# A change to a kernel

A Trainium2 kernel in Tile for eight cores. Each change is traced through the code before it is run; then its result is given, and at the end why.

## The reference

~~~python
import numpy as np
import jax
import jax.numpy as jnp
def _softmax(x, axis=-1):
    return jax.nn.softmax(x, axis=axis)
def _gelu(x):
    return jax.nn.gelu(x, approximate=True)
def _silu(x):
    return jax.nn.silu(x)
def _sigmoid(x):
    return jax.nn.sigmoid(x)
def _layernorm(x, axis=-1, eps=1e-05):
    m = jnp.mean(x, axis=axis, keepdims=True)
    v = jnp.var(x, axis=axis, keepdims=True)
    return (x - m) / jnp.sqrt(v + eps)
def _scatter_add(tgt, idx, src, axis=0):
    return tgt.at[idx].add(src)
def _segment_sum(src, seg, n):
    return jax.ops.segment_sum(src, seg, n)
kernel_name = 'mk_adaln_ffn_d1_seqx_r4_936328'
def setup_float32(seed: int=0):
    np.random.seed(seed)
    _w = jnp.asarray
    def _rec_inputs():
        import jax
        import jax.numpy as jnp
        _rk = jax.random.key(0)
        x = -1.394e-06 + 0.9999 * jax.random.normal(jax.random.fold_in(_rk, 1), (16, 256, 512), jnp.float32)
        _lenS = 256 - jax.random.randint(jax.random.fold_in(_rk, 7), (16,), 0, max(1, 256 // 4) + 1, jnp.int32)
        _lenS2 = 256 - jax.random.randint(jax.random.fold_in(_rk, 8), (16,), 0, max(1, 256 // 4) + 1, jnp.int32)
        cond_2048 = -0.00499425 + 1.0058 * jax.random.normal(jax.random.fold_in(_rk, 11), (16, 512), jnp.float32)
        return (x, cond_2048)
    x, cond_2048 = _rec_inputs()
    def _L0_cond_setup():
        import jax, jax.numpy as jnp
        import numpy as np
        B, T, D = (16, 128, 512)
        key = jax.random.key(0)
        k0, k1, k2, k3 = jax.random.split(key, 4)
        scale = 1.0 / np.sqrt(D)
        return {'initial_state': jax.random.normal(k0, (B, D), jnp.float32), 'inputs': jax.random.normal(k1, (B, T, D), jnp.float32), 'W_ih': jax.random.normal(k2, (D, 3 * D), jnp.float32) * scale, 'W_hh': jax.random.normal(k3, (D, 3 * D), jnp.float32) * scale, 'b_ih': jnp.zeros((3 * D,), jnp.float32), 'b_hh': jnp.zeros((3 * D,), jnp.float32)}
    _L0_cond_all = _L0_cond_setup()
    _L0_cond_in = {k: v for k, v in _L0_cond_all.items() if k in ('W_ih', 'W_hh', 'b_ih', 'b_hh')}
    del _L0_cond_all
    def _L0_ffn_setup():
        import jax, jax.numpy as jnp
        import numpy as np
        TOP_K = 2
        key = jax.random.key(0)
        ks = jax.random.split(key, 5)
        B, T, D, E, H = (4, 512, 512, 8, 352)
        s = 1.0 / np.sqrt(D)
        sh = 1.0 / np.sqrt(H)
        return {'x': jax.random.normal(ks[0], (B, T, D), dtype=jnp.float32), 'Wg': jax.random.normal(ks[1], (E, D), dtype=jnp.float32) * s, 'W1': jax.random.normal(ks[2], (E, H, D), dtype=jnp.float32) * s, 'W2': jax.random.normal(ks[3], (E, H, D), dtype=jnp.float32) * s, 'W3': jax.random.normal(ks[4], (E, D, H), dtype=jnp.float32) * sh}
    _L0_ffn_all = _L0_ffn_setup()
    _L0_ffn_in = {k: v for k, v in _L0_ffn_all.items() if k in ('Wg', 'W1', 'W2', 'W3')}
    del _L0_ffn_all
    return {'x': x, 'cond_2048': cond_2048, 'L0_cond_W_ih': _L0_cond_in['W_ih'], 'L0_cond_W_hh': _L0_cond_in['W_hh'], 'L0_cond_b_ih': _L0_cond_in['b_ih'], 'L0_cond_b_hh': _L0_cond_in['b_hh'], 'L0_ffn_Wg': _L0_ffn_in['Wg'], 'L0_ffn_W1': _L0_ffn_in['W1'], 'L0_ffn_W2': _L0_ffn_in['W2'], 'L0_ffn_W3': _L0_ffn_in['W3']}
def reference_float32(x, cond_2048, L0_cond_W_ih, L0_cond_W_hh, L0_cond_b_ih, L0_cond_b_hh, L0_ffn_Wg, L0_ffn_W1, L0_ffn_W2, L0_ffn_W3):
    import jax
    import jax.numpy as jnp
    def _L0_cond_ref(initial_state, inputs, W_ih, W_hh, b_ih, b_hh):
        import jax, jax.numpy as jnp
        import numpy as np
        B, T, D = (16, 128, 512)
        def cell(h, x):
            gi = x @ W_ih + b_ih
            gh = h @ W_hh + b_hh
            i_r, i_z, i_n = jnp.split(gi, 3, axis=-1)
            h_r, h_z, h_n = jnp.split(gh, 3, axis=-1)
            r = jax.nn.sigmoid(i_r + h_r)
            z = jax.nn.sigmoid(i_z + h_z)
            n = jnp.tanh(i_n + r * h_n)
            h_new = (1.0 - z) * n + z * h
            return (h_new, h_new)
        xs = jnp.swapaxes(inputs, 0, 1)
        _, hs = jax.lax.scan(cell, initial_state, xs)
        return jnp.swapaxes(hs, 0, 1)
    def _L0_ffn_ref(x, Wg, W1, W2, W3):
        import jax, jax.numpy as jnp
        import numpy as np
        TOP_K = 2
        E = Wg.shape[0]
        scores = jnp.einsum('btd,ed->bte', x, Wg)
        topk_s, topk_i = jax.lax.top_k(scores, TOP_K)
        probs = jax.nn.softmax(topk_s, axis=-1)
        onehot = (topk_i[..., None] == jnp.arange(E)).astype(x.dtype)
        w = jnp.einsum('btk,btke->bte', probs, onehot)
        y = jnp.zeros_like(x)
        for e in range(E):
            h = jax.nn.silu(jnp.einsum('btd,hd->bth', x, W1[e])) * jnp.einsum('btd,hd->bth', x, W2[e])
            y = y + w[..., e:e + 1] * jnp.einsum('bth,dh->btd', h, W3[e])
        return y
    x = x + _L0_ffn_ref(_L0_cond_ref(cond_2048, x, L0_cond_W_ih, L0_cond_W_hh, L0_cond_b_ih, L0_cond_b_hh), L0_ffn_Wg, L0_ffn_W1, L0_ffn_W2, L0_ffn_W3)
    return x
_drawn_inputs = setup_float32
def setup_float32(seed=0):
    import zlib
    import numpy as np
    out = dict(_drawn_inputs(seed))
    spreads = {'L0_cond_b_ih': (0.0, 0.1), 'L0_cond_b_hh': (0.0, 0.323)}
    factors = {'cond_2048': 3.616}
    for name, (base, spread) in spreads.items():
        noise = np.random.default_rng([zlib.crc32(name.encode()), seed]).standard_normal(out[name].shape)
        drawn = base * np.exp(spread * noise) if base else spread * noise
        out[name] = jnp.asarray(drawn.astype(out[name].dtype))
    for name, factor in factors.items():
        out[name] = (out[name] * factor).astype(out[name].dtype)
    return out
def setup_inputs():
    return {k: jnp.asarray(v).astype(jnp.bfloat16) for k, v in setup_float32(0).items()}
def reference(**inputs):
    out = reference_float32(**{k: v.astype(jnp.float32) for k, v in inputs.items()})
    return jax.tree.map(lambda v: v.astype(jnp.bfloat16), out)
~~~

## The kernel

This version passes the check below. Parts that the changes do not touch are left out, as marked.

~~~python
import concourse.bass as bass
import concourse.tile as tile
from concourse import mybir
from concourse.libnrt import PhysicalAddress, get_dma_mask_from_physical, logical_to_physical_core_id
from concourse.masks import make_identity
ACT = mybir.ActivationFunctionType
OP = mybir.AluOpType
F32 = mybir.dt.float32
BF = mybir.dt.bfloat16
L = 8
C = 32
NB = 2
NC = NB * C
PASSES = 3
M = L // 2
RING = 8
CAP = 256
TOL = 2.0 ** -14
def input_shard_spec():
    ax = ("core_a", "core_b", "hbm")
    return {"x": (ax, None, None), "cond_2048": (ax, None)}
def kernel(tc: tile.TileContext, ins: dict, outs: list) -> None:
# ... lines 23 to 28 left out
    NT = 24
    with tc.sbuf_pool(name="const", bufs=1) as cp, tc.sbuf_pool(name="work", bufs=2) as wp:
# ... lines 31 to 34 left out
        stage = cp.tile([128, 128], BF, name="stage")
# ... lines 36 to 40 left out
        xt = w3p.tile([128, 4, 512], BF, name="xt")
# ... lines 42 to 44 left out
        wih_s = w3p.tile([128, 4, 1536], BF, name="wih_s")
        whh_s = w3p.tile([128, 4, 1536], BF, name="whh_s")
# ... lines 47 to 51 left out
        def late(i):
            tc.add_manual_dep(i.ins, last.ins.name, mybir.DependencyInfo(mybir.DependencyClass.Sync, mybir.DependencyReason.DATA), reason="recurrent weights first")
        w1t = cp.tile([128, 4, 2848], BF, name="w1t")
        w2t = cp.tile([128, 4, 2848], BF, name="w2t")
        nc.gpsimd.memset(w1t[:, :, 2816:2848], 0.0)
        nc.gpsimd.memset(w2t[:, :, 2816:2848], 0.0)
        w3t = cp.tile([128, NT, 512], BF, name="w3t")
# ... lines 59 to 65 left out
        for k in range(4):
            t = w3s.tile([128, 8, 384], BF, name="w3n")
# ... lines 68 to 71 left out
        xres = cp.tile([128, 4, 512], BF, name="xres")
        xv = x[:, :, :].rearrange("b (c l) d -> (b c) l d", l=L)
        for lo in range(2):
            late(nc.sync.dma_start(out=xres[lo * 64:(lo + 1) * 64, :, :], in_=xv[:, lo:L:2, :]))
        ident = cp.tile([128, 128], BF, name="ident")
        make_identity(nc, ident[:])
        ones = cp.tile([128, 1], BF, name="ones")
        nc.vector.memset(ones[:], 1.0)
        iota8 = cp.tile([128, 8], F32, name="iota8")
        nc.gpsimd.iota(iota8[:], pattern=[[1, 8]], base=0, channel_multiplier=0,
                       allow_small_or_imprecise_dtypes=True)
        iota8e = cp.tile([128, 8], F32, name="iota8e")
        nc.gpsimd.iota(iota8e[:], pattern=[[CAP, 8]], base=0, channel_multiplier=0,
                       allow_small_or_imprecise_dtypes=True)
        iotac = cp.tile([128, 128], BF, name="iotac")
        nc.gpsimd.iota(iotac[:], pattern=[[1, 128]], base=0, channel_multiplier=0,
                       allow_small_or_imprecise_dtypes=True)
        iota16 = cp.tile([128, 128], BF, name="iota16")
        nc.gpsimd.iota(iota16[:], pattern=[[0, 8], [1, 16]], base=0, channel_multiplier=0,
                       allow_small_or_imprecise_dtypes=True)
        tok2 = cp.tile([128, 2], F32, name="tok2")
        nc.gpsimd.iota(tok2[:], pattern=[[256, 2]], base=0, channel_multiplier=2,
                       allow_small_or_imprecise_dtypes=True)
        allone = cp.tile([128, 128], BF, name="allone")
        nc.gpsimd.memset(allone[:], 1.0)
        before = cp.tile([128, 128], BF, name="before")
        nc.gpsimd.affine_select(out=before[:], in_=allone[:], compare_op=OP.is_gt, fill=0.0, base=0,
                                pattern=[[1, 128]], channel_multiplier=-1)
        pcol = cp.tile([128, 8], F32, name="pcol")
# ... lines 101 to 105 left out
        mod16 = cp.tile([128, 8, 16], F32, name="mod16")
        prow = cp.tile([128, 8, 16], F32, name="prow")
        nc.gpsimd.iota(mod16[:], pattern=[[0, 8], [1, 16]], base=0, channel_multiplier=0,
                       allow_small_or_imprecise_dtypes=True)
        pmod = cp.tile([128, 1], F32, name="pmod")
        nc.gpsimd.iota(pmod[:], pattern=[[0, 1]], base=0, channel_multiplier=1,
                       allow_small_or_imprecise_dtypes=True)
        pdiv = cp.tile([128, 8], F32, name="pdiv")
        psum16 = cp.tile([128, 1], F32, name="psum16")
        nc.vector.tensor_tensor(out=pdiv[:], in0=pcol[:], in1=iota8[:], op=OP.mult)
        nc.vector.tensor_reduce(out=psum16[:], in_=pdiv[:], axis=mybir.AxisListType.X, op=OP.add)
        nc.vector.scalar_tensor_tensor(out=pmod[:], in0=psum16[:], scalar=-16.0, in1=pmod[:], op0=OP.mult, op1=OP.add)
        nc.vector.tensor_scalar(out=prow[:], in0=mod16[:], scalar1=pmod[:], scalar2=None, op0=OP.is_equal)
        neg1 = cp.tile([128, 1], BF, name="neg1")
        nc.vector.memset(neg1[:], -1.0)
        hs4 = cp.tile([128, 512, 4], BF, name="hs4")
        hgr = [cp.tile([128, CAP + 1, 4], BF, name=f"hg{i}") for i in range(RING)]
        gidx = [cp.tile([128, 129], mybir.dt.uint16, name=f"gidx{i}") for i in range(2)]
        for t in gidx:
            nc.gpsimd.memset(t[:, 128:129], 0)
        pr = cp.tile([128, 2, 4], F32, name="pr")
        cidx = cp.tile([128, 4, 2, 8], mybir.dt.uint16, name="cidx")
        cnt = cp.tile([1, 18], mybir.dt.int32, name="cnt")
        mx = cp.tile([128, 4, 8], F32, name="mx")
        ix = cp.tile([128, 4, 8], mybir.dt.uint32, name="ix")
        s_all = [cp.tile([128, CAP], BF, name=f"s{i}") for i in range(3)]
        for t in s_all:
            nc.gpsimd.memset(t[:], 0.0)
        yv = [cp.tile([128, CAP, 8, 4], BF, name=f"yv{i}") for i in range(2)]
        for t in yv:
            nc.gpsimd.memset(t[:], 0.0)
        fin = cp.tile([128, 4, NB, C], BF, name="fin")
        hsx = [cp.tile([128, 4, NB, 34], BF, name=f"hsx{i}") for i in range(2)]
        for i in range(2):
            nc.vector.memset(hsx[i][:], 0.0)
        ha = cp.tile([128, 2, L, NC], BF, name="ha")
        hb = cp.tile([128, 2, L, NC], BF, name="hb")
        hh = [ha, hb]
        brz = cp.tile([128, 12], F32, name="brz")
        bhn = cp.tile([128, 4, NC], BF, name="bhn")
        wgt = cp.tile([128, 4, 8], BF, name="wgt")
        gi = w3p.tile([128, 12, L, NC], BF, name="gi")
        with tc.psum_pool(name="ps0", bufs=1) as ps0, tc.psum_pool(name="ps1", bufs=4) as ps1:
            stp = ps0.tile([128, 128], BF, name="stp")
# ... lines 150 to 157 left out
            for m in range(12):
                g = ps1.tile([128, 512], F32, name="g")
# ... lines 160 to 163 left out
                if m % 2:
                    nc.vector.tensor_scalar(out=gi[:, m], in0=src, scalar1=brz[:, m:m + 1], scalar2=None, op0=OP.add)
                else:
                    nc.scalar.activation(out=gi[:, m], in_=src, func=ACT.Identity, bias=brz[:, m:m + 1])
        def hs(k):
            return hh[k // 2][:, k % 2].rearrange("p l n -> p (l n)")
        pxg = tc.psum_pool(name="psx", bufs=1)
        px = pxg.__enter__()
        sm = px.tile([128, 512], F32, name="sm")
        lists = px.tile([128, 512], F32, name="lists")
        tht = lists[:].bitcast(BF).rearrange("p (c d) -> p c d", c=2)
        bank = [px.tile([128, 512], F32, name=f"bank{i}") for i in range(6)]
        for t in bank[0:3]:
            nc.vector.memset(t[:, CAP:2 * CAP], 0.0)
        gate = {(g, X): bank[i][:, 0:2 * NC].rearrange("p (m n) -> p m n", m=2)
                for i, (g, X) in enumerate((g, X) for g in "rnz" for X in range(2))}
        def score(j):
            cols = slice((j + 2) % 4 * 128, (j + 2) % 4 * 128 + 128)
            sc = sm[:, j * 8:(j + 1) * 8]
            for k in range(4):
                nc.tensor.matmul(sc, lhsT=hs(k)[:, cols], rhs=wgt[:, k, :], start=(k == 0), stop=(k == 3), skip_group_check=True)
            scs = wp.tile([128, 8], F32, name="scs")
            nc.vector.tensor_copy(out=scs[:], in_=sc)
            nc.vector.max(out=mx[:, j, :], in_=scs[:])
            nc.vector.max_index(out=ix[:, j, :], in_max=mx[:, j, :], in_values=scs[:])
        def spread(j, engs):
            for X in range(2):
                src = hh[X][:, :, (2 * j + M) % L:(2 * j + M) % L + 2, :].rearrange("p k l n -> p k (l n)")
                dst = hs4[:, j * 128:(j + 1) * 128, 2 * X:2 * X + 2].rearrange("p n k -> p k n")
                if engs[X] is nc.scalar:
                    nc.scalar.copy(out=dst, in_=src)
                else:
                    engs[X].tensor_copy(out=dst, in_=src)
        rt = {}
        def route1(hf, ve):
            js = slice(2 * hf, 2 * hf + 2)
            ixf = wp.tile([128, 2, 2], F32, name="ixf")
            ve.tensor_copy(out=ixf[:], in_=ix[:, js, 0:2].rearrange("p j c -> p c j"))
            oc = wp.tile([128, 2, 2, 8], F32, name="oc")
            nc.vector.tensor_tensor(out=oc[:].rearrange("p c j e -> p (c j) e"),
                             in0=ixf[:].rearrange("p c j -> p (c j)").unsqueeze(2).to_broadcast([128, 4, 8]),
                             in1=iota8[:].unsqueeze(1).to_broadcast([128, 4, 8]), op=OP.is_equal)
            oo = wp.tile([128, 2, 8], BF, name="oo")
            ve.tensor_tensor(out=oo[:], in0=oc[:, 0], in1=oc[:, 1], op=OP.add)
            rt[hf] = oc, oo
        def route2(hf, ve):
            js = slice(2 * hf, 2 * hf + 2)
            oc, oo = rt[hf]
            rp = sm[:, 32 + hf * 16:48 + hf * 16].rearrange("p (j e) -> p j e", e=8)
            nc.tensor.matmul(rp, lhsT=before[:], rhs=oo[:], start=True, stop=False, skip_group_check=True)
            nc.tensor.matmul(rp[:, 1, :], lhsT=allone[:], rhs=oo[:, 0, :], start=False, stop=True, skip_group_check=True)
            tot = sm[0:1, 64 + hf * 8:72 + hf * 8]
            for q in range(2):
                nc.tensor.matmul(tot, lhsT=ones[:], rhs=oo[:, q, :], start=(q == 0), stop=(q == 1), skip_group_check=True)
            at = wp.tile([128, 2, 8], F32, name="at")
            nc.vector.tensor_tensor(out=at[:], in0=rp, in1=iota8e[:].unsqueeze(1).to_broadcast([128, 2, 8]), op=OP.add)
            sl = wp.tile([128, 2, 2, 8], F32, name="sl")
            nc.vector.tensor_tensor(out=sl[:].rearrange("p c j e -> p c (j e)"), in0=oc[:].rearrange("p c j e -> p c (j e)"),
                             in1=at[:].rearrange("p j e -> p (j e)").unsqueeze(1).to_broadcast([128, 2, 16]), op=OP.mult)
            so = wp.tile([128, 2, 2], F32, name="so")
            nc.vector.tensor_reduce(out=so[:].rearrange("p j c -> p c j"), in_=sl[:], axis=mybir.AxisListType.X, op=OP.add)
            sof = so[:].rearrange("p j c -> p (j c)")
            hi0 = wp.tile([128, 4], F32, name="hi0")
            hi = wp.tile([128, 4], F32, name="hi")
            lo = wp.tile([128, 4], F32, name="lo")
            nc.vector.tensor_scalar(out=hi0[:], in0=sof, scalar1=1.0 / 16, scalar2=-15.0 / 32, op0=OP.mult, op1=OP.add)
            nc.vector.tensor_scalar(out=hi0[:], in0=hi0[:], scalar1=1.5 * 2.0 ** 23, scalar2=None, op0=OP.add)
            nc.vector.tensor_scalar(out=hi[:], in0=hi0[:], scalar1=-1.5 * 2.0 ** 23, scalar2=None, op0=OP.add)
            nc.vector.scalar_tensor_tensor(out=lo[:], in0=hi[:], scalar=-16.0, in1=sof, op0=OP.mult, op1=OP.add)
            rt[hf] = hi, lo, so, sof, tot
        def route2b(hf, ve):
            hi, lo, so, sof, tot = rt[hf]
            lh = wp.tile([128, 4, 128], BF, name="lh")
            hh_ = wp.tile([128, 4, 128], BF, name="hh_")
            for q in range(4):
                nc.vector.tensor_scalar(out=lh[:, q, :], in0=iota16[:], scalar1=lo[:, q:q + 1], scalar2=None, op0=OP.is_equal)
                nc.vector.tensor_scalar(out=hh_[:, q, :], in0=iotac[:], scalar1=hi[:, q:q + 1], scalar2=tok2[:, q // 2:q // 2 + 1],
                                 op0=OP.is_equal, op1=OP.mult)
            nc.vector.tensor_scalar(out=cnt[:, hf * 8:hf * 8 + 8], in0=tot, scalar1=1.0, scalar2=None, op0=OP.max)
            nc.vector.tensor_reduce(out=cnt[:, 16 + hf:17 + hf], in_=cnt[:, hf * 8:hf * 8 + 8], axis=mybir.AxisListType.X, op=OP.max)
            rt[hf] = hi, lo, so, sof, lh, hh_
        def route3(hf, ve):
            js = slice(2 * hf, 2 * hf + 2)
            hi, lo, so, sof, lh, hh_ = rt[hf]
            gl = lists[:, hf * 128:hf * 128 + 128]
            for q in range(4):
                nc.tensor.matmul(gl, lhsT=lh[:, q, :], rhs=hh_[:, q, :],
                                 start=(q == 0), stop=(q == 3), skip_group_check=True)
            nc.vector.tensor_copy(out=gidx[hf][:, 0:128], in_=gl)
        def route4(hf, ve):
            js = slice(2 * hf, 2 * hf + 2)
            hi, lo, so, sof, lh, hh_ = rt[hf]
            ef = wp.tile([128, 2, 2], F32, name="ef")
            ve.tensor_scalar(out=ef[:], in0=ix[:, js, 0:2], scalar1=1.0 - 8.0 * CAP, scalar2=None, op0=OP.mult)
            yo = wp.tile([128, 4], F32, name="yo")
            nc.vector.scalar_tensor_tensor(out=yo[:], in0=sof, scalar=8.0, in1=ef[:].rearrange("p j c -> p (j c)"), op0=OP.mult, op1=OP.add)
            sb = wp.tile([128, 4, 8], F32, name="sb")
            nc.vector.scalar_tensor_tensor(out=sb[:], in0=yo[:].unsqueeze(2).to_broadcast([128, 4, 8]),
                                    scalar=2.0, in1=pcol[:].unsqueeze(1).to_broadcast([128, 4, 8]),
                                    op0=OP.mult, op1=OP.mult)
            lst = sm[:, 80 + hf * 32:112 + hf * 32]
            nc.tensor.matmul(lst, lhsT=prow[:].rearrange("p a b -> p (a b)"), rhs=sb[:].rearrange("p a b -> p (a b)"),
                             start=True, stop=True, skip_group_check=True)
            nc.vector.tensor_copy(out=cidx[:, js].rearrange("p j c s -> p (j c s)"), in_=lst)
            dm = wp.tile([128, 2], F32, name="dm")
            ve.tensor_tensor(out=dm[:], in0=mx[:, js, 0], in1=mx[:, js, 1], op=OP.subtract)
            th = wp.tile([128, 2], F32, name="th")
            nc.scalar.activation(out=th[:], in_=dm[:], func=ACT.Tanh, scale=0.5)
            for c in range(2):
                ve.tensor_scalar(out=pr[:, c, js], in0=th[:], scalar1=0.5 - c, scalar2=0.5, op0=OP.mult, op1=OP.add)
        def gather(i):
            hf, e = divmod(i, 8)
            nc.gpsimd.indirect_copy(out=hgr[i % RING][:].rearrange("p n k -> p (n k)").bitcast(F32).rearrange("p (n k) -> p n k", k=2),
                                    data=hs4[:, hf * 256:hf * 256 + 256, :].rearrange("p n k -> p (n k)").bitcast(F32).rearrange("p (n k) -> p n k", k=2),
                                    idxs=gidx[hf][:, e * 16:e * 16 + 17], i_know_this_is_slow=True)
        why = "a count of at most CAP tokens, at least one after the max with 1"
        pn = [nc.tensor.shape_register(i) for i in range(16)]
        pg = [nc.tensor.shape_register(16 + i) for i in range(16)]
        an = [nc.scalar.shape_register(i) for i in range(16)]
        a2 = [nc.scalar.shape_register(16 + i) for i in range(8)]
        ay = [nc.scalar.shape_register(24 + i) for i in range(8)]
        cv = {}
        def counts(hf):
            _, v = nc.values_load_multi_w_load_instructions(
                cnt[0:1, hf * 8:hf * 8 + 8], engines=[mybir.EngineType.PE, mybir.EngineType.Activation], min_val=1, max_val=CAP,
                skip_runtime_bounds_check_because=why)
            nc.tensor.move_shape(pn[hf * 8:hf * 8 + 4], [[(1, c)] for c in v[0:4]])
            nc.tensor.move_shape(pg[hf * 8:hf * 8 + 4], [[(4, c)] for c in v[0:4]])
            nc.tensor.move_shape(pn[hf * 8 + 4:hf * 8 + 8], [[(1, c)] for c in v[4:8]])
            nc.tensor.move_shape(pg[hf * 8 + 4:hf * 8 + 8], [[(4, c)] for c in v[4:8]])
            for q in range(0, 8, 4):
                nc.scalar.move_shape(an[hf * 8 + q:hf * 8 + q + 4], [[(1, c)] for c in v[q:q + 4]])
            cv[hf] = v
        def counts2(hf):
            v = cv[hf]
            for q in range(0, 8, 4):
                nc.scalar.move_shape(a2[q:q + 4], [[(1, c), (CAP, 2)] for c in v[q:q + 4]])
                nc.scalar.move_shape(ay[q:q + 4], [[(32, c), (1, 2)] for c in v[q:q + 4]])
        if True:
            def one_step(prev, cur, l):
                with tc.manual_schedule(engines={mybir.EngineType.PE, mybir.EngineType.Activation, mybir.EngineType.DVE}):
                    step(prev, cur, l)
            def step(prev, cur, l):
                def hk(k):
                    if l == 0:
                        return prev[:, k, :, 1:33]
                    return hh[k // 2][:, k % 2, l - 1, :]
                def hold(X):
                    if l == 0:
                        return prev[:, 2 * X:2 * X + 2, :, 1:33]
                    return hh[X][:, :, l - 1, :].rearrange("p k (b c) -> p k b c", b=NB)
                def hnew(X):
                    if cur is fin:
                        return fin[:, 2 * X:2 * X + 2, :, :]
                    if l < L - 1:
                        return hh[X][:, :, l, :].rearrange("p k (b c) -> p k b c", b=NB)
                    return cur[:, 2 * X:2 * X + 2, :, 2:34]
                cell(hk, hold, hnew, lambda m: gi[:, m:m + 2, l, :])
            def cell(hk, hold, hnew, gin):
                ps = gate
                def inject(gname, X):
                    m0 = {"r": 0, "z": 4, "n": 8}[gname]
                    src = bhn[:, 2 * X:2 * X + 2, :] if gname == "n" else gin(m0 + 2 * X)
                    nc.tensor.matmul(ps[gname, X], lhsT=ident[:], rhs=src, start=True, stop=False, skip_group_check=True)
                def mm(gname, X, ks):
                    m0 = {"r": 0, "z": 4, "n": 8}[gname] + 2 * X
                    for mi in range(2):
                        for k in ks:
                            nc.tensor.matmul(ps[gname, X][:, mi, :],
                                             lhsT=whh_s[:, k, (m0 + mi) * 128:(m0 + mi + 1) * 128],
                                             rhs=hk(k), start=False, stop=False, skip_group_check=True)
                KA, KB, KK = (0, 1), (2, 3), (0, 1, 2, 3)
# ... lines 336 to 353 left out
                T = {}
                for X in range(2):
                    for nm in ("r", "z", "zc", "u", "n", "v", "w"):
                        T[nm, X] = wp.tile([128, 2, NC], BF, name=f"{nm}{X}")
                def sig(g, X, scale=1.0, dst=None):
                    nc.scalar.activation(out=T[dst or g, X][:], in_=ps[g, X], func=ACT.Sigmoid, scale=scale)
                def tanh(X):
                    nc.scalar.activation(out=T["n", X][:], in_=T["u", X][:], func=ACT.Tanh)
                def f4(a):
                    return a.rearrange("p k (b c) -> p k b c", b=NB)
                def umul(X):
                    nc.vector.tensor_tensor(out=T["u", X][:], in0=ps["n", X], in1=T["r", X][:], op=OP.mult)
                def uadd(X):
                    nc.vector.tensor_tensor(out=T["u", X][:], in0=T["u", X][:], in1=gin(8 + 2 * X), op=OP.add)
                def vmul(X):
                    nc.vector.tensor_tensor(out=f4(T["v", X][:]), in0=f4(T["z", X][:]), in1=hold(X), op=OP.mult)
                def wmul(X):
                    nc.vector.tensor_tensor(out=T["w", X][:], in0=T["zc", X][:], in1=T["n", X][:], op=OP.mult)
                def hadd(X):
                    nc.vector.tensor_tensor(out=hnew(X), in0=f4(T["v", X][:]), in1=f4(T["w", X][:]), op=OP.add)
# ... lines 374 to 391 left out
            def ends():
                for X in range(2):
                    nc.gpsimd.tensor_copy(out=hh[X][:, :, L - 1, :].rearrange("p k (b c) -> p k b c", b=NB),
                                          in_=hsx[0][:, 2 * X:2 * X + 2, :, 2:34])
            def differ(e0, e1, n):
                d = wp.tile([128, 4, NB, C], BF, name="d")
                d2 = wp.tile([128, 4, NB, C], BF, name="d2")
                q2 = wp.tile([128, 4, NB, C], BF, name="q2")
                chk = sm[0:1, 144:144 + n * NB].rearrange("p (b c) -> p b c", b=NB)
                for X in range(2):
                    ks = slice(2 * X, 2 * X + 2)
                    nc.vector.tensor_tensor(out=d[:, ks, :, 0:n], in0=e1(X), in1=e0(X), op=OP.subtract)
                    nc.vector.tensor_tensor(out=d2[:, ks, :, 0:n], in0=d[:, ks, :, 0:n], in1=d[:, ks, :, 0:n], op=OP.mult)
                    for k in range(2):
                        nc.scalar.activation(out=q2[:, 2 * X + k, :, 0:n], in_=e1(X)[:, k], func=ACT.Square, scale=TOL ** 0.5)
                for k in range(4):
                    nc.tensor.matmul(chk, lhsT=ones[:], rhs=d2[:, k, :, 0:n], start=(k == 0), stop=False, skip_group_check=True)
                    nc.tensor.matmul(chk, lhsT=neg1[:], rhs=q2[:, k, :, 0:n], start=False, stop=(k == 3), skip_group_check=True)
                cm = wp.tile([1, 1], F32, name="cm")
                nc.vector.tensor_reduce(out=cm[:], in_=chk, axis=mybir.AxisListType.XY, op=OP.max)
                nc.vector.tensor_scalar(out=ci[:], in0=cm[:], scalar1=0.0, scalar2=None, op0=OP.is_gt)
            warm = cp.tile([128, 1], F32, name="warm")
            nc.vector.memset(warm[:], 0.0)
            ci = cp.tile([1, 1], mybir.dt.int32, name="ci")
# ... lines 416 to 470 left out
        for X in range(2):
            nc.vector.tensor_copy(out=hh[X][:, :, M - 1, :].rearrange("p k (b c) -> p k b c", b=NB), in_=fin[:, 2 * X:2 * X + 2])
        w3sg.__exit__(None, None, None)
        w3g.__exit__(None, None, None)
        evg = tc.sbuf_pool(name="moe", bufs=1, reuse_waits="tile")
        evp = evg.__enter__()
        wq = tc.sbuf_pool(name="moew", bufs=3, reuse_waits="tile")
        mp = wq.__enter__()
        every = [evp.tile([128, 8, 512], BF, name=f"every{j}") for j in range(4)]
        if True:
            ccg = tc.collective(replica_groups=[list(range(8))], shared_outs=[t[:] for t in every], sems=4)
            cc = ccg.__enter__()
            ov = out[:, :, :].rearrange("(r b) (c l) d -> (b c) r l d", r=8, l=L)
            def send(j):
                for arm in tc.SwitchCoreId([mybir.EngineType.Pool, mybir.EngineType.SP], n=256):
                    rank = arm.logical % 8
                    first = arm.logical - rank
                    phys = [logical_to_physical_core_id(first + r, arm.pa.node_id) for r in range(8)]
                    if rank:
                        to = PhysicalAddress.from_phys(phys[0])
                        cc.remote_dma(every[j][:, rank, :], every[j][:, 0, :], remote_sem=cc.sems[j], local_sem=None,
                                      pid=to.pnc, routing_id=to.rid,
                                      dma_engine_mask=get_dma_mask_from_physical(arm.pa.phys, phys[0]))
                    else:
                        if j == 0:
                            cc.wait_entry_barrier(synchronizes=[every[0][:]])
                        got = sum(bin(get_dma_mask_from_physical(p, phys[0])).count("1") for p in phys[1:])
                        cc.wait_inc(cc.sems[j], got, acquire=[every[j][:]])
                        for lo in range(2):
                            nc.sync.dma_start(out=ov[:, :, (2 * j + M) % L + lo, :], in_=every[j][lo * 64:(lo + 1) * 64, :, :])
            hg, gs = {}, {}
            abt = [t[:].rearrange("p (w n) -> p w n", w=2) for t in bank[0:3]]
            gyt = [t[:].rearrange("p (w n) -> p w n", w=2) for t in bank[3:6]]
            turnc = [0]
            def gy():
                turnc[0] += 1
                return gyt[turnc[0] % 3]
            def up(i):
                hf, e = divmod(i, 8)
                gs[i] = mp.tile([128, 3, CAP], BF, name="gs")
                for t, h0 in enumerate((0, 128, 256)):
                    ab = abt[t]
                    for w, wt in enumerate((w1t, w2t)):
                        for k in range(4):
                            nc.tensor.matmul(ab[:, w, :].shape_from_register(pn[i]),
                                             lhsT=wt[:, k, e * 352 + h0:e * 352 + h0 + 128],
                                             rhs=hgr[i % RING][:, 0:CAP, k].shape_from_register(pg[i]),
                                             start=(k == 0), stop=(k == 3), skip_group_check=True)
                    st = s_all[t]
                    nc.scalar.activation(out=st[:, :].shape_from_register(an[i]),
                                         in_=ab[:, 0, :].shape_from_register(an[i]), func=ACT.Silu)
                    nc.vector.tensor_tensor(out=gs[i][:, t, :], in0=ab[:, 1, :], in1=st[:, :], op=OP.mult)
            def down(i):
                hf, e = divmod(i, 8)
                for m2 in range(2):
                    y = gy()
                    for mi in range(2):
                        m = 2 * m2 + mi
                        for t, h0 in enumerate((0, 128, 256)):
                            nc.tensor.matmul(y[:, mi, :].shape_from_register(pn[i]),
                                             lhsT=w3t[:, e * 3 + t, m * 128:(m + 1) * 128],
                                             rhs=gs[i][:, t, :].shape_from_register(pn[i]),
                                             start=(t == 0), stop=(t == 2), skip_group_check=True)
                    nc.scalar.activation(
                        out=yv[hf][:, :, e, 2 * m2:2 * m2 + 2].rearrange("p s k -> p k s").shape_from_register(ay[e]),
                        in_=y.shape_from_register(a2[e]), func=ACT.Copy)
            gts, tts = {}, {}
            def pick(hf):
                gt = mp.tile([128, 2, 2, 128, 4], BF, name="gt")
                gts[hf] = gt
                def read(n):
                    nc.gpsimd.indirect_copy(out=gt[:].rearrange("p a c n k -> p (a c n) k").bitcast(F32),
                                            data=yv[hf][:, 0:n].rearrange("p s e k -> p (s e) k").bitcast(F32),
                                            idxs=cidx[:, 2 * hf:2 * hf + 2].rearrange("p j c s -> p (j c s)"),
                                            i_know_this_is_slow=True)
                top = nc.values_load(cnt[0:1, 16 + hf:17 + hf], engines=[mybir.EngineType.Pool], min_val=1, max_val=CAP)
                with tc.If(top > 88) as cmp:
                    read(CAP)
                with cmp.Else():
                    read(88)
            def turn(j, tt):
                tts[j] = tt
                for c in range(2):
                    for k in range(4):
                        nc.tensor.transpose(tts[j][:, c, k * 128:(k + 1) * 128], gts[j // 2][:, j % 2, c, :, k], ident[:])
            def finish(j):
                tt = tts[j]
                a0 = mp.tile([128, 512], BF, name="a0")
                a1 = mp.tile([128, 512], BF, name="a1")
                nc.scalar.activation(out=a1[:], in_=tt[:, 1, :], func=ACT.Copy, scale=pr[:, 1, j:j + 1])
                nc.vector.scalar_tensor_tensor(out=a0[:], in0=tt[:, 0, :], scalar=pr[:, 0, j:j + 1], in1=xres[:, (j + 2) % 4, :],
                                               op0=OP.mult, op1=OP.add)
                nc.vector.tensor_tensor(out=every[j][:, 0, :], in0=a0[:], in1=a1[:], op=OP.add)
                send(j)
            for i in range(4, 8):
                gather(i)
            for i in range(17):
                if i < 16:
                    up(i)
                if i >= 1:
                    down(i - 1)
                if i == 0:
                    score(3)
                    spread(3, (nc.scalar, nc.vector))
                    route1(1, nc.vector)
                    route2(1, nc.vector)
                    route2b(1, nc.vector)
                if i == 1:
                    route3(1, nc.vector)
                if i == 2:
                    route4(1, nc.vector)
                    for q in range(8, 11):
                        gather(q)
                if 2 < i < 8:
                    gather(i + 8)
                if i == 6:
                    counts(1)
                if i == 8:
                    counts2(1)
                if i == 12:
                    pick(0)
                if i in (14, 15):
                    turn(i - 14, tht)
                    finish(i - 14)
            pick(1)
            tail = bank[3][:].bitcast(BF).rearrange("p (c d) -> p c d", c=2)
            turn(2, tht)
            turn(3, tail)
            finish(2)
            finish(3)
            ccg.__exit__(None, None, None)
        pxg.__exit__(None, None, None)
        wq.__exit__(None, None, None)
        evg.__exit__(None, None, None)
~~~

## The check

Each version is built for the chip and then run in the instruction-level simulator with its race detector on. The run must end, and the outputs must be finite and agree with the reference within bounds. A version can fail by a data race, a semaphore race, a deadlock, NaN or inf, wrong values, a read of memory that it has not written, or a refusal by the build. The simulator fills memory that was never written with NaN and refuses most reads of bytes that still belong to an earlier tile. Tile gives a tile its slot at its first write; tiles of one tag take their slots in the order in which the code first writes them, while other ready work may be reordered; a deadlock over slots is found when the kernel is built.

## Change 1, to the kernel above

~~~diff
--- before.py
+++ after.py
@@ -14,6 +14,7 @@
 PASSES = 3
 M = L // 2
 RING = 8
+EA = 5
 CAP = 256
 TOL = 2.0 ** -14
 def input_shard_spec():
@@ -124,16 +125,19 @@
         for t in gidx:
             nc.gpsimd.memset(t[:, 128:129], 0)
         pr = cp.tile([128, 2, 4], F32, name="pr")
-        cidx = cp.tile([128, 4, 2, 8], mybir.dt.uint16, name="cidx")
-        cnt = cp.tile([1, 18], mybir.dt.int32, name="cnt")
+        cidx = [cp.tile([128, 2, 2, 8], mybir.dt.uint16, name=f"cidx{i}") for i in range(3)]
+        cnt = cp.tile([1, 16], mybir.dt.int32, name="cnt")
         mx = cp.tile([128, 4, 8], F32, name="mx")
         ix = cp.tile([128, 4, 8], mybir.dt.uint32, name="ix")
         s_all = [cp.tile([128, CAP], BF, name=f"s{i}") for i in range(3)]
         for t in s_all:
             nc.gpsimd.memset(t[:], 0.0)
-        yv = [cp.tile([128, CAP, 8, 4], BF, name=f"yv{i}") for i in range(2)]
+        parts = [(0, 0, 8), (1, 0, EA), (1, EA, 8)]
+        yv = [cp.tile([128, 1 + CAP * (e1 - e0), 4], BF, name=f"yv{i}") for i, (_, e0, e1) in enumerate(parts)]
         for t in yv:
             nc.gpsimd.memset(t[:], 0.0)
+        negid = cp.tile([128, 128], BF, name="negid")
+        nc.vector.tensor_scalar(out=negid[:], in0=ident[:], scalar1=-1.0, scalar2=None, op0=OP.mult)
         fin = cp.tile([128, 4, NB, C], BF, name="fin")
         hsx = [cp.tile([128, 4, NB, 34], BF, name=f"hsx{i}") for i in range(2)]
         for i in range(2):
@@ -171,7 +175,6 @@
         px = pxg.__enter__()
         sm = px.tile([128, 512], F32, name="sm")
         lists = px.tile([128, 512], F32, name="lists")
-        tht = lists[:].bitcast(BF).rearrange("p (c d) -> p c d", c=2)
         bank = [px.tile([128, 512], F32, name=f"bank{i}") for i in range(6)]
         for t in bank[0:3]:
             nc.vector.memset(t[:, CAP:2 * CAP], 0.0)
@@ -240,7 +243,6 @@
                 nc.vector.tensor_scalar(out=hh_[:, q, :], in0=iotac[:], scalar1=hi[:, q:q + 1], scalar2=tok2[:, q // 2:q // 2 + 1],
                                  op0=OP.is_equal, op1=OP.mult)
             nc.vector.tensor_scalar(out=cnt[:, hf * 8:hf * 8 + 8], in0=tot, scalar1=1.0, scalar2=None, op0=OP.max)
-            nc.vector.tensor_reduce(out=cnt[:, 16 + hf:17 + hf], in_=cnt[:, hf * 8:hf * 8 + 8], axis=mybir.AxisListType.X, op=OP.max)
             rt[hf] = hi, lo, so, sof, lh, hh_
         def route3(hf, ve):
             js = slice(2 * hf, 2 * hf + 2)
@@ -253,24 +255,30 @@
         def route4(hf, ve):
             js = slice(2 * hf, 2 * hf + 2)
             hi, lo, so, sof, lh, hh_ = rt[hf]
-            ef = wp.tile([128, 2, 2], F32, name="ef")
-            ve.tensor_scalar(out=ef[:], in0=ix[:, js, 0:2], scalar1=1.0 - 8.0 * CAP, scalar2=None, op0=OP.mult)
-            yo = wp.tile([128, 4], F32, name="yo")
-            nc.vector.scalar_tensor_tensor(out=yo[:], in0=sof, scalar=8.0, in1=ef[:].rearrange("p j c -> p (j c)"), op0=OP.mult, op1=OP.add)
-            sb = wp.tile([128, 4, 8], F32, name="sb")
-            nc.vector.scalar_tensor_tensor(out=sb[:], in0=yo[:].unsqueeze(2).to_broadcast([128, 4, 8]),
-                                    scalar=2.0, in1=pcol[:].unsqueeze(1).to_broadcast([128, 4, 8]),
-                                    op0=OP.mult, op1=OP.mult)
-            lst = sm[:, 80 + hf * 32:112 + hf * 32]
-            nc.tensor.matmul(lst, lhsT=prow[:].rearrange("p a b -> p (a b)"), rhs=sb[:].rearrange("p a b -> p (a b)"),
-                             start=True, stop=True, skip_group_check=True)
-            nc.vector.tensor_copy(out=cidx[:, js].rearrange("p j c s -> p (j c s)"), in_=lst)
+            for w, (h, e0, e1) in enumerate(parts):
+                if h != hf:
+                    continue
+                yo = wp.tile([128, 4], F32, name="yo")
+                ve.tensor_scalar(out=yo[:], in0=sof, scalar1=1.0 - CAP * e0, scalar2=None, op0=OP.add)
+                if e1 - e0 < 8:
+                    inside = wp.tile([128, 4], F32, name="inside")
+                    nc.vector.tensor_scalar(out=inside[:], in0=sof, scalar1=CAP * (e0 or e1) - 0.5, scalar2=None,
+                                            op0=OP.is_gt if e0 else OP.is_lt)
+                    ve.tensor_tensor(out=yo[:], in0=yo[:], in1=inside[:], op=OP.mult)
+                sb = wp.tile([128, 4, 8], F32, name="sb")
+                nc.vector.scalar_tensor_tensor(out=sb[:], in0=yo[:].unsqueeze(2).to_broadcast([128, 4, 8]),
+                                               scalar=2.0, in1=pcol[:].unsqueeze(1).to_broadcast([128, 4, 8]),
+                                               op0=OP.mult, op1=OP.mult)
+                lst = sm[:, 80 + w * 32:112 + w * 32]
+                nc.tensor.matmul(lst, lhsT=prow[:].rearrange("p a b -> p (a b)"), rhs=sb[:].rearrange("p a b -> p (a b)"),
+                                 start=True, stop=True, skip_group_check=True)
+                nc.vector.tensor_copy(out=cidx[w][:].rearrange("p j c s -> p (j c s)"), in_=lst)
             dm = wp.tile([128, 2], F32, name="dm")
-            ve.tensor_tensor(out=dm[:], in0=mx[:, js, 0], in1=mx[:, js, 1], op=OP.subtract)
+            ve.tensor_tensor(out=dm[:], in0=mx[:, js, 1], in1=mx[:, js, 0], op=OP.subtract)
             th = wp.tile([128, 2], F32, name="th")
             nc.scalar.activation(out=th[:], in_=dm[:], func=ACT.Tanh, scale=0.5)
             for c in range(2):
-                ve.tensor_scalar(out=pr[:, c, js], in0=th[:], scalar1=0.5 - c, scalar2=0.5, op0=OP.mult, op1=OP.add)
+                ve.tensor_scalar(out=pr[:, c, js], in0=th[:], scalar1=c - 0.5, scalar2=0.5, op0=OP.mult, op1=OP.add)
         def gather(i):
             hf, e = divmod(i, 8)
             nc.gpsimd.indirect_copy(out=hgr[i % RING][:].rearrange("p n k -> p (n k)").bitcast(F32).rearrange("p (n k) -> p n k", k=2),
@@ -298,7 +306,7 @@
             v = cv[hf]
             for q in range(0, 8, 4):
                 nc.scalar.move_shape(a2[q:q + 4], [[(1, c), (CAP, 2)] for c in v[q:q + 4]])
-                nc.scalar.move_shape(ay[q:q + 4], [[(32, c), (1, 2)] for c in v[q:q + 4]])
+                nc.scalar.move_shape(ay[q:q + 4], [[(4, c), (1, 2)] for c in v[q:q + 4]])
         if True:
             def one_step(prev, cur, l):
                 with tc.manual_schedule(engines={mybir.EngineType.PE, mybir.EngineType.Activation, mybir.EngineType.DVE}):
@@ -397,7 +405,7 @@
                 d = wp.tile([128, 4, NB, C], BF, name="d")
                 d2 = wp.tile([128, 4, NB, C], BF, name="d2")
                 q2 = wp.tile([128, 4, NB, C], BF, name="q2")
-                chk = sm[0:1, 144:144 + n * NB].rearrange("p (b c) -> p b c", b=NB)
+                chk = sm[0:1, 256:256 + n * NB].rearrange("p (b c) -> p b c", b=NB)
                 for X in range(2):
                     ks = slice(2 * X, 2 * X + 2)
                     nc.vector.tensor_tensor(out=d[:, ks, :, 0:n], in0=e1(X), in1=e0(X), op=OP.subtract)
@@ -481,23 +489,24 @@
             ccg = tc.collective(replica_groups=[list(range(8))], shared_outs=[t[:] for t in every], sems=4)
             cc = ccg.__enter__()
             ov = out[:, :, :].rearrange("(r b) (c l) d -> (b c) r l d", r=8, l=L)
-            def send(j):
+            def send(js):
                 for arm in tc.SwitchCoreId([mybir.EngineType.Pool, mybir.EngineType.SP], n=256):
                     rank = arm.logical % 8
                     first = arm.logical - rank
                     phys = [logical_to_physical_core_id(first + r, arm.pa.node_id) for r in range(8)]
-                    if rank:
-                        to = PhysicalAddress.from_phys(phys[0])
-                        cc.remote_dma(every[j][:, rank, :], every[j][:, 0, :], remote_sem=cc.sems[j], local_sem=None,
-                                      pid=to.pnc, routing_id=to.rid,
-                                      dma_engine_mask=get_dma_mask_from_physical(arm.pa.phys, phys[0]))
-                    else:
-                        if j == 0:
-                            cc.wait_entry_barrier(synchronizes=[every[0][:]])
-                        got = sum(bin(get_dma_mask_from_physical(p, phys[0])).count("1") for p in phys[1:])
-                        cc.wait_inc(cc.sems[j], got, acquire=[every[j][:]])
-                        for lo in range(2):
-                            nc.sync.dma_start(out=ov[:, :, (2 * j + M) % L + lo, :], in_=every[j][lo * 64:(lo + 1) * 64, :, :])
+                    for j in js:
+                        if rank:
+                            to = PhysicalAddress.from_phys(phys[0])
+                            cc.remote_dma(every[j][:, rank, :], every[j][:, 0, :], remote_sem=cc.sems[j], local_sem=None,
+                                          pid=to.pnc, routing_id=to.rid,
+                                          dma_engine_mask=get_dma_mask_from_physical(arm.pa.phys, phys[0]))
+                        else:
+                            if j == 0:
+                                cc.wait_entry_barrier(synchronizes=[every[0][:]])
+                            got = sum(bin(get_dma_mask_from_physical(p, phys[0])).count("1") for p in phys[1:])
+                            cc.wait_inc(cc.sems[j], got, acquire=[every[j][:]])
+                            for lo in range(2):
+                                nc.sync.dma_start(out=ov[:, :, (2 * j + M) % L + lo, :], in_=every[j][lo * 64:(lo + 1) * 64, :, :])
             hg, gs = {}, {}
             abt = [t[:].rearrange("p (w n) -> p w n", w=2) for t in bank[0:3]]
             gyt = [t[:].rearrange("p (w n) -> p w n", w=2) for t in bank[3:6]]
@@ -505,6 +514,9 @@
             def gy():
                 turnc[0] += 1
                 return gyt[turnc[0] % 3]
+            def place(hf, e):
+                w, e0 = [(w, e0) for w, (h, e0, e1) in enumerate(parts) if h == hf and e0 <= e < e1][0]
+                return yv[w][:, 1 + (e - e0) * CAP:1 + (e - e0 + 1) * CAP]
             def up(i):
                 hf, e = divmod(i, 8)
                 gs[i] = mp.tile([128, 3, CAP], BF, name="gs")
@@ -532,36 +544,43 @@
                                              rhs=gs[i][:, t, :].shape_from_register(pn[i]),
                                              start=(t == 0), stop=(t == 2), skip_group_check=True)
                     nc.scalar.activation(
-                        out=yv[hf][:, :, e, 2 * m2:2 * m2 + 2].rearrange("p s k -> p k s").shape_from_register(ay[e]),
+                        out=place(hf, e)[:, :, 2 * m2:2 * m2 + 2].rearrange("p s k -> p k s").shape_from_register(ay[e]),
                         in_=y.shape_from_register(a2[e]), func=ACT.Copy)
-            gts, tts = {}, {}
-            def pick(hf):
-                gt = mp.tile([128, 2, 2, 128, 4], BF, name="gt")
-                gts[hf] = gt
-                def read(n):
-                    nc.gpsimd.indirect_copy(out=gt[:].rearrange("p a c n k -> p (a c n) k").bitcast(F32),
-                                            data=yv[hf][:, 0:n].rearrange("p s e k -> p (s e) k").bitcast(F32),
-                                            idxs=cidx[:, 2 * hf:2 * hf + 2].rearrange("p j c s -> p (j c s)"),
-                                            i_know_this_is_slow=True)
-                top = nc.values_load(cnt[0:1, 16 + hf:17 + hf], engines=[mybir.EngineType.Pool], min_val=1, max_val=CAP)
-                with tc.If(top > 88) as cmp:
-                    read(CAP)
-                with cmp.Else():
-                    read(88)
-            def turn(j, tt):
-                tts[j] = tt
-                for c in range(2):
-                    for k in range(4):
-                        nc.tensor.transpose(tts[j][:, c, k * 128:(k + 1) * 128], gts[j // 2][:, j % 2, c, :, k], ident[:])
-            def finish(j):
-                tt = tts[j]
-                a0 = mp.tile([128, 512], BF, name="a0")
-                a1 = mp.tile([128, 512], BF, name="a1")
-                nc.scalar.activation(out=a1[:], in_=tt[:, 1, :], func=ACT.Copy, scale=pr[:, 1, j:j + 1])
-                nc.vector.scalar_tensor_tensor(out=a0[:], in0=tt[:, 0, :], scalar=pr[:, 0, j:j + 1], in1=xres[:, (j + 2) % 4, :],
-                                               op0=OP.mult, op1=OP.add)
-                nc.vector.tensor_tensor(out=every[j][:, 0, :], in0=a0[:], in1=a1[:], op=OP.add)
-                send(j)
+            gts = {}
+            def pick(w):
+                gts[w] = mp.tile([128, 2, 2, 128, 4], BF, name="gt")
+                nc.gpsimd.indirect_copy(out=gts[w][:].rearrange("p a c n k -> p (a c n) k").bitcast(F32),
+                                        data=yv[w][:].bitcast(F32), idxs=cidx[w][:].rearrange("p j c s -> p (j c s)"),
+                                        i_know_this_is_slow=True)
+            def merge(j, w, a, b, dif, first=True):
+                if first and dif:
+                    nc.tensor.matmul(b[:], lhsT=ident[:], rhs=xres[:, (j + 2) % 4, :], start=True, stop=False, skip_group_check=True)
+                for k in range(4):
+                    blk = slice(k * 128, (k + 1) * 128)
+                    y0, y1 = (gts[w][:, j % 2, c, :, k] for c in range(2))
+                    if dif:
+                        nc.tensor.matmul(a[:, blk], lhsT=y0, rhs=negid[:], start=first, stop=False, skip_group_check=True)
+                        nc.tensor.matmul(b[:, blk], lhsT=y0, rhs=ident[:], start=False, stop=False, skip_group_check=True)
+                        nc.tensor.matmul(a[:, blk], lhsT=y1, rhs=ident[:], start=False, stop=False, skip_group_check=True)
+                    else:
+                        nc.tensor.matmul(a[:, blk], lhsT=y0, rhs=ident[:], start=first, stop=False, skip_group_check=True)
+                        nc.tensor.matmul(b[:, blk], lhsT=y1, rhs=ident[:], start=first, stop=False, skip_group_check=True)
+            def finish(j, a, b, how):
+                o = every[j][:, 0, :]
+                t0 = mp.tile([128, 512], BF, name="t0")
+                t1 = mp.tile([128, 512], BF, name="t1")
+                p0, p1 = pr[:, 0, j:j + 1], pr[:, 1, j:j + 1]
+                if how == "sep":
+                    nc.scalar.activation(out=t1[:], in_=b[:], func=ACT.Copy, scale=p1)
+                    nc.vector.scalar_tensor_tensor(out=t0[:], in0=a[:], scalar=p0, in1=xres[:, (j + 2) % 4, :], op0=OP.mult, op1=OP.add)
+                    nc.vector.tensor_tensor(out=o, in0=t0[:], in1=t1[:], op=OP.add)
+                    return
+                nc.scalar.copy(out=t0[:], in_=b[:])
+                if how == "act":
+                    nc.scalar.activation(out=t1[:], in_=a[:], func=ACT.Copy, scale=p1)
+                    nc.vector.tensor_tensor(out=o, in0=t0[:], in1=t1[:], op=OP.add)
+                else:
+                    nc.vector.scalar_tensor_tensor(out=o, in0=a[:], scalar=p1, in1=t0[:], op0=OP.mult, op1=OP.add)
             for i in range(4, 8):
                 gather(i)
             for i in range(17):
@@ -571,33 +590,42 @@
                     down(i - 1)
                 if i == 0:
                     score(3)
-                    spread(3, (nc.scalar, nc.vector))
+                    spread(3, (nc.vector, nc.vector))
                     route1(1, nc.vector)
+                if i == 1:
                     route2(1, nc.vector)
+                if i == 2:
                     route2b(1, nc.vector)
-                if i == 1:
+                if i == 3:
                     route3(1, nc.vector)
-                if i == 2:
+                    for q in range(8, 12):
+                        gather(q)
+                if 3 < i < 8:
+                    gather(i + 8)
+                if i == 5:
                     route4(1, nc.vector)
-                    for q in range(8, 11):
-                        gather(q)
-                if 2 < i < 8:
-                    gather(i + 8)
                 if i == 6:
                     counts(1)
                 if i == 8:
                     counts2(1)
-                if i == 12:
+                if i == 9:
                     pick(0)
-                if i in (14, 15):
-                    turn(i - 14, tht)
-                    finish(i - 14)
-            pick(1)
-            tail = bank[3][:].bitcast(BF).rearrange("p (c d) -> p c d", c=2)
-            turn(2, tht)
-            turn(3, tail)
-            finish(2)
-            finish(3)
+                if i in (12, 13):
+                    merge(i - 12, 0, lists, sm, True)
+                    finish(i - 12, lists, sm, "act")
+                if i == 13:
+                    pick(1)
+                    send((0, 1))
+                if i == 16:
+                    merge(2, 1, lists, sm, False)
+                    merge(3, 1, bank[0], bank[1], True)
+            pick(2)
+            with tc.manual_schedule(engines={mybir.EngineType.PE, mybir.EngineType.Activation, mybir.EngineType.DVE}):
+                merge(2, 2, lists, sm, False, False)
+                merge(3, 2, bank[0], bank[1], True, False)
+                finish(2, lists, sm, "sep")
+                finish(3, bank[0], bank[1], "dif")
+            send((2, 3))
             ccg.__exit__(None, None, None)
         pxg.__exit__(None, None, None)
         wq.__exit__(None, None, None)
~~~

### Trace

1. Hunks in order.
   - `EA = 5`.
   - `cidx` becomes three [128,2,2,8] tiles, and `cnt` shrinks to [1,16].
   - `parts` is added, with three `yv` of 2049, 1281 and 769 slots; `negid` is new.
   - `tht` and the max-count reduce are dropped.
   - `route4` is rewritten per part, with `lst` at `sm[80+w*32]`; the signs of `dm` and `pr` flip.
   - `ay` step goes from 32 to 4; `chk` moves to column 256.
   - `send(js)` loops over j.
   - `place`, `pick(w)`, `merge` and `finish` replace `pick`, `turn` and `finish`, with `lists`, `sm`, `bank[0]` and `bank[1]` as fp32 accumulators.
   - The schedule of the 17 trips changes.

2. Space. `yv` was 2 × 16384 bytes; it is now 16392 + 10248 + 6152 = 32792, and `negid` adds 256. The `gt` tag keeps 4096 bytes × 3, and `t0`/`t1` replace `a0`/`a1` at the same size. Growth is a few hundred bytes. `negid` reads `ident`, which `make_identity(nc, ident[:])` writes earlier in the code.

3. Do the indices match the new layout? `sof` = 256e + rank.
   - For w=0, yo = sof + 1, and `place` starts expert e at slot 1 + 256e: equal.
   - For w=2, e=6, rank 3: sof = 1539, yo = 1539 + 1 − 1280 = 260, and `place` gives 1 + 256 + 3 = 260.
   - `inside` for w=1 tests sof < 1279.5, for w=2 sof > 1279.5, so each pair is in exactly one part. The other part gets yo = 0, slot 0, which only `nc.gpsimd.memset(t[:], 0.0)` writes: zeros.
   - The factor 2.0 counts fp32 words, two to a slot; the greatest index is 4096, which fits uint16.

4. Do the `sm` columns collide? `lst` takes 80–111, 112–143 and 144–175; `chk` starts at 256. Scores end at 32, `rp` at 64, `tot` at 80. All are disjoint.

5. Probabilities: th = tanh((m1−m0)/2), p0 = 0.5 − 0.5·th, p1 = 0.5 + 0.5·th. This is the two-way softmax. "dif" gives x + y0 + p1(y1−y0), algebraically the reference's sum.

6. Order in the trips.
   - Trip 3: `route3(1)` writes `gidx[1]`, then `gather(8..11)` fill `hgr[0..3]`; `up(3)` was already issued in that trip, so the old readers precede.
   - Trip 7: `gather(15)` fills `hgr[7]` after `up(7)`.
   - `counts(1)` at trip 6 reads `cnt` written by `route2b(1)` at trip 2.
   - `counts2(1)` at trip 8 follows `down(7)`, the last user of half 0's `ay`.
   - `pick(0)` at 9 follows `down(7)`. `pick(1)` at 13 follows `down(12)`, whose expert is 4, the last in part 1. `pick(2)` follows `down(15)`.
   Every producer is issued before its reader, and Tile draws the semaphores from those accesses.

7. `send((0,1))`: is there a circular wait? Both `every[0]` and `every[1]` are produced by PE, Activation and DVE, which wait for `pick(0)`, earlier on Pool. Rank 0 waits `cc.sems[0]` then `cc.sems[1]`, in the order the others send. Each j has its own semaphore, and the counts are computed as before. No cycle appears.

8. Operand legality. In "sep" and "dif" the `scalar_tensor_tensor` has one PSUM tensor input; `xres` and `t0` are in SBUF. "act" reads PSUM on ScalarE. The merges write fp32 of at most 512 columns, one bank. No GpSimd instruction touches PSUM.

9. First merge, j=0, w=0, dif. `b` is opened once over all 512 columns, then takes y0 with `start=False`. For `a`, k=0: columns 0–127 get −y0 with `start=first` (True), then +y1 with `start=False`. k=1 opens columns 128–255 with a fresh start. The Trainium skill's PSUM page says a starting matmul clears the written bits, not the data, of the whole 2 KiB bank on the quadrants written. So k=1 clears the bits of block 0, but block 0 already holds its finished y1 − y0 and nothing adds to it later. j=0 and j=1 come out right.

10. Do j=2 and j=3 add to a block later? `merge(2, 1, lists, sm, False)` runs with first=True, and `merge(2, 2, lists, sm, False, False)` adds the second part with `start=False`. The first call issues `nc.tensor.matmul(a[:, blk], lhsT=y0, rhs=ident[:], start=first, stop=False, skip_group_check=True)` for k = 0, 1, 2, 3, all in the one bank `lists`, all with start True.
    - k=0: bits 0–127 set.
    - k=1: whole bank cleared, bits 128–255 set.
    - k=2: cleared, bits 256–383 set.
    - k=3: cleared, bits 384–511 set.
    At the end only block 3 carries its bits. `sm` goes the same way through `b`.

11. The second call, k=0, writes columns 0–127 with start False. The bits there are clear, so by the same rule it overwrites instead of adding. Part 1's values in blocks 0, 1 and 2 are lost. For a token whose choice lies in experts 0–4, part 2 fetched slot 0, so zeros replace its output. Block 3 adds correctly.

12. For j=3: `b` in `bank[1]` was opened once by the `xres` matmul over 512 columns, so its bits stay set and x + y0 is complete. `a` in `bank[0]` is opened four times with `start=first`. In the second call the −y0 matmul on blocks 0–2 overwrites part 1's difference, and the following y1 adds to that. So y1−y0 keeps only part 2's terms on 384 of 512 columns.

13. Could another line restore the bits? Between the two calls stands `pick(2)`, a Pool copy into SBUF; no matmul sets those columns. ScalarE and VectorE writes do not change the bits in any case. Could a different PE order of the k blocks help? Whichever start runs last leaves just its own block set, so three blocks lose data on any order.

14. Is anything unwritten read, or NaN? Every column of `lists`, `sm`, `bank[0]` and `bank[1]` is written by the first call and again by the second with finite values. The results stay finite, and `skip_group_check=True` declares no group check on these matmuls. The left-out lines hold part of the cell and the first half's route calls; they cannot touch the bits between the two merges.

15. Weighing: indices, slots, schedule and waits close. The certain fault is the repeated `start=True` within one bank followed by a later accumulation, dropping the contribution of experts 0–4 in three quarters of the columns for j=2 and 3. That is a large, finite error on every core and every schedule. The forecast is wrong values.

Verdict before the run: it gives wrong values (chance of passing: 5 in 100).

### Result

The version gave wrong values.

~~~text
AssertionError: relative error 1.782957e-01 > 2e-2
assert 0.17829570334823583 < 0.02
~~~

## Trying a fix

Steps 10 to 12 found it: the relative error 1.782957e-01 against 2e-2 is the loss of part 1 in three column blocks for j=2 and j=3. A repair can leave one starting matmul per bank: block 0's in `a`, and in `b` when `dif` is False. The `xres` matmul already serves the other case.

~~~diff
--- before.py
+++ after.py
@@ -560,10 +560,10 @@
                     y0, y1 = (gts[w][:, j % 2, c, :, k] for c in range(2))
                     if dif:
-                        nc.tensor.matmul(a[:, blk], lhsT=y0, rhs=negid[:], start=first, stop=False, skip_group_check=True)
+                        nc.tensor.matmul(a[:, blk], lhsT=y0, rhs=negid[:], start=first and k == 0, stop=False, skip_group_check=True)
                         nc.tensor.matmul(b[:, blk], lhsT=y0, rhs=ident[:], start=False, stop=False, skip_group_check=True)
                         nc.tensor.matmul(a[:, blk], lhsT=y1, rhs=ident[:], start=False, stop=False, skip_group_check=True)
                     else:
-                        nc.tensor.matmul(a[:, blk], lhsT=y0, rhs=ident[:], start=first, stop=False, skip_group_check=True)
-                        nc.tensor.matmul(b[:, blk], lhsT=y1, rhs=ident[:], start=first, stop=False, skip_group_check=True)
+                        nc.tensor.matmul(a[:, blk], lhsT=y0, rhs=ident[:], start=first and k == 0, stop=False, skip_group_check=True)
+                        nc.tensor.matmul(b[:, blk], lhsT=y1, rhs=ident[:], start=first and k == 0, stop=False, skip_group_check=True)
             def finish(j, a, b, how):
                 o = every[j][:, 0, :]
~~~

Block 0's start clears the bank; blocks 1 to 3 find clear bits, overwrite and set them. No later start touches that bank, so the second merge adds in all four blocks. The new risk is order: block 0 must be first on PE, and the first merges lie outside `manual_schedule`. All four blocks wait for the same `gt` tile and the same bank, so code order should hold. Space and counts stay. A fault hidden behind the first is possible but looks unlikely. Chance of passing: 88 in 100.

The patched version passed the check.

The run confirms that, for each j, one start in each accumulator bank is enough to bring the output within the bounds. It was made in the simulator, not on a chip. The patch cures the fault: the second merge now adds to part 1 in every block, and no order is added and no part of the change given up. The three changed flags were tested together only, and the code shows no other place to mend.

## Why change 1 failed

The rule that decides the case is on the Trainium skill's PSUM page: a first matmul clears the has_written bits, not the data, of the whole 2 KiB bank on the quadrants it writes, and a later matmul without that flag overwrites where the bit is clear. Before the change `turn` filled the blocks by transposes, each written once and never added to, so cleared bits did no harm. By that page a chip would compute the same wrong sums without an error; not run there.

The trace in hindsight. The forecast was right. Steps 10 and 11 decided it, and step 12 rightly parts `bank[0]` from `bank[1]`. Step 15, and with it the first sentence on the fix, is too broad for j=3: `bank[1]` keeps x + y0 whole, so what is dropped there is the experts 0–4 share of the difference y1−y0, not their whole contribution.

Step 7 is false in "Rank 0 waits `cc.sems[0]` then `cc.sems[1]`": `cc.wait_inc` executes nothing by default and only declares the count; the later `nc.sync.dma_start` reads of `every[j]`, named in `acquire=`, wait for it. The finding of no cycle does not suffer.

Recounted and right: 32792 bytes of `yv`, slot 260, index 4096, `sm` columns up to 175. The patched version passes with the same schedule, sends and index arithmetic, which settles those doubts for the check. Step 14 speaks of left-out lines; the finding does not rest on it.

To carry over. When a change turns one-shot PSUM block writes into sums continued by a later call, list every `start=True` in that bank: none may run between the first write of a block on its quadrants and the last addition to that block, since each one clears the bits of all blocks in the bank on its quadrants. A start after the last addition does no harm to the finished sum in columns that it does not write; where the next j reuses the bank and overwrites them, `finish` has to have read the sum first.
